# A change to a kernel

A Trainium2 kernel in Tile. Each change is traced through the code before it is run; then its result is given, and at the end why.

## The inputs

From the reference program:

~~~python
kernel_name = 'mk_conv_attn_hybrid_d2_conv_nchw384_2a8d00'
~~~

The reference program's inputs, by name, type and shape:

~~~text
x: float32 [8, 384, 32, 32]
L0_conv_qkv_w: float32 [384, 1152]
L0_conv_qkv_b: float32 [1152]
L0_conv_proj_w: float32 [384, 384]
L0_conv_proj_b: float32 [384]
L0_conv_mlp_w1: float32 [2, 192]
L0_conv_mlp_b1: float32 [192]
L0_conv_mlp_w2: float32 [192, 8]
L0_conv_mlp_b2: float32 [8]
L1_attn_qkv_w: float32 [1152, 384]
L1_attn_proj_w: float32 [384, 384]
L1_attn_proj_b: float32 [384]
L1_ffn_W1: float32 [1536, 384]
L1_ffn_b1: float32 [1536]
L1_ffn_W2: float32 [384, 1536]
L1_ffn_b2: float32 [384]
~~~

## The kernel

This version passes the check below. Parts that the changes do not touch are left out, as marked.

~~~python
from contextlib import ExitStack
import concourse.bass as bass
import concourse.tile as tile
from concourse import bass_isa, mybir
from concourse._compat import with_exitstack
from concourse.bass import ts
from concourse.masks import make_identity
F32 = mybir.dt.float32
F32R = mybir.dt.float32r
AF = mybir.ActivationFunctionType
ALU = mybir.AluOpType
AX = mybir.AxisListType
PSUM = bass.MemoryType.PSUM
DRAM = bass.MemoryType.DRAM
P = 128
QP = P // 2
B, C, IH, IW = 8, 384, 32, 32
N = IH * IW
KC = C // P
MT = N // P
HALF = 512
NH = N // HALF
H0, D0 = 8, 48
S0 = 64
NP0 = H0 // 2
NF0 = NP0 - 1
FR = D0 // NF0
HID = 192
HC = HID // 2
RW = 2 * IW - 1
NREL = RW * RW
QROWS = P // IW
GW = 2 * IH - QROWS
GROUPS = 32
H1, D1 = 6, 64
NP1 = H1 // 2
FF = 4 * C
FC = FF // P
NG = 5
# ... lines 40 to 43 left out
class _Later:
    def __init__(self):
        self.due = []
    def after(self, steps, work):
        self.due.append([steps, work])
    def step(self):
        for d in self.due:
            d[0] -= 1
        ready = [d for d in self.due if d[0] <= 0]
        self.due = [d for d in self.due if d[0] > 0]
        for d in ready:
# ... lines 55 to 58 left out
def _pipeline(units, first, second):
    held = []
    for u in units:
        held.append((u, first(u)))
        if len(held) > LAG:
            second(*held.pop(0))
    for h in held:
        second(*h)
class _Shared:
    def __init__(self, tc, ctx):
        nc = tc.nc
        self.pool = ctx.enter_context(tc.tile_pool(name="s_pool", bufs=1))
        self.ps = ctx.enter_context(tc.tile_pool(name="s_ps", bufs=4, space=PSUM))
        self.rsqrt = self.pool.tile([P, 1], F32, tag="rsqrt", name="rsqrt")
        nc.gpsimd.memset(self.rsqrt, -0.5)
        self.ones = self.pool.tile([P, P], F32, tag="ones", name="ones")
        nc.gpsimd.memset(self.ones, 1.0)
    def mm2(self, name):
        return self.ps.tile([P, NH, HALF], F32, tag="p", name=name)
    def image(self, name):
# ... lines 79 to 135 stand in the diff
    kept = keep.enter_context(tc.tile_pool(name="a_kept", bufs=1, side="right"))
    with ExitStack() as ctx:
        const = ctx.enter_context(tc.tile_pool(name="a_const", bufs=1))
        qkp = ctx.enter_context(tc.tile_pool(name="a_qk", bufs=NP0))
        ep = ctx.enter_context(tc.tile_pool(name="a_e", bufs=9))
        small = ctx.enter_context(tc.tile_pool(name="a_small", bufs=2))
        dram = keep.enter_context(tc.tile_pool(name="a_dram", bufs=2, space=DRAM))
        mm2 = shared.mm2
        rsqrt = shared.rsqrt
        def etile(name, shape=(P, N)):
            return ep.tile(list(shape), F32, tag="e", name=name)
        def flat2(t):
            return t.rearrange("p h q -> p (h q)")
        later = _Later()
        over = kept.tile([P, 1], F32, tag="over", name="over")
        nc.gpsimd.memset(over, -1.0)
        SP = S0 - D0
        v = const.tile([P, MT, H0, S0], F32, tag="v", name="v")
        nc.gpsimd.memset(v, 1.0)
        def backwards(last, *dims):
            dims = [(1, n) if isinstance(n, int) else n for n in dims]
            return bass.AP(last.tensor, last.offset, [last.ap[0]] + [[-s, n] for s, n in dims])
        QT, QN = 32, 2 * HALF
        rel = etile("rel")
        w1 = const.tile([P, HID], F32, tag="w1", name="w1")
        b1 = const.tile([HC, 2], F32, tag="b1", name="b1")
        w2 = const.tile([HC, 2, QT], F32, tag="w2", name="w2")
        b2 = const.tile([P, 1], F32, tag="b2", name="b2")
        nc.vector.memset(rel, 0.0)
        nc.vector.memset(w2, 0.0)
        nc.vector.memset(b2, 0.0)
        for g in range(P // QT):
            at = g * QN
# ... lines 169 to 181 stand in the diff
            for k in range(KC):
                nc.sync.dma_start(t[:, k], x[b, ts(k, P)].rearrange("p h w -> p (h w)"))
            return t
        first = load(0)
        grow = const.tile([P, H0, GW, IW], F32, tag="grow", name="grow")
        assert FR == S0 - D0
        both = shared.weights("w0")
        wqk = both[:, 0 : KC * 2 * C].rearrange(
            "p (k s h d) -> p k s h d", k=KC, s=2, d=S0
        )
        wv = both[:, KC * 2 * C :].rearrange("p (k c) -> p k c", k=KC)
        bqk = const.tile([P, 2, NF0], F32, tag="bqk", name="bqk")
        bv = const.tile([P, C], F32, tag="bv", name="bv")
        wp = kept.tile([P, NF0, C], F32, tag="wp", name="wp")
        wl = kept.tile([P, C], F32, tag="wl", name="wl")
        bp = kept.tile([P, KC], F32, tag="bp", name="bp")
        nc.gpsimd.memset(wl, 0.0)
        qkv_w, qkv_b = ins["L0_conv_qkv_w"], ins["L0_conv_qkv_b"]
        raw = grow.rearrange("p h w x -> p (h w x)")[:, 0 : KC * 2 * C].rearrange(
            "p (k s c) -> p k s c", k=KC, s=2
        )
        nc.sync.dma_start(
# ... lines 204 to 209 stand in the diff
                nc.vector.tensor_copy(
                    wqk[:, :, s, :, 0:D0],
                    raw[:, :, s, 0:whole].rearrange("p k (h d) -> p k h d", d=D0),
                )
                for j in range(2):
                    at = whole + j * D0
                    nc.vector.tensor_copy(
                        wqk[:, :, s, j::2, D0:S0],
                        raw[:, :, s, at : at + D0].rearrange("p k (c d) -> p k c d", d=FR),
                    )
        def load_bias_qk():
            with nc.allow_non_contiguous_dma(reason="a bias, once"):
                for j in range(2):
                    for row, n, at, step in (
                        (j * S0, D0, j * D0, 2 * D0),
# ... lines 225 to 239 stand in the diff
                for row, n, at, step in (
# ... lines 241 to 255 stand in the diff
            hids = {}
            for k in range(2):
                for a in range(2):
                    ph = mm2(f"ph{r}{k}{a}")
                    for i in range(2):
                        g = 2 * a + i
                        nc.tensor.matmul(
                            ph[0:HC, i], w1[g * QT : g * QT + 2, ts(k, HC)],
                            rel[g * QT : g * QT + 2, ts(r, HALF)], start=True, stop=True,
                        )
                    hid = etile(f"hid{r}{k}{a}", (HC, 2, HALF))
                    nc.scalar.activation(
                        hid.rearrange("p i q -> p (i q)"), ph[0:HC].rearrange("p i q -> p (i q)"),
                        AF.Gelu, bias=b1[:, k : k + 1],
                    )
                    hids[k, a] = hid
            return hids
        tiny = const.tile([P, 2], F32, tag="tiny", name="tiny")
        nc.gpsimd.memset(tiny, 0.0)
        def table_part(r, hids):
            pb = mm2(f"pb{r}")
            for k in range(2):
                for g in range(P // QT):
                    nc.tensor.matmul(
                        pb[ts(g, QT), 0], w2[:, k, :], hids[k, g // 2][:, g % 2],
                        start=(k == 0), stop=(k == 1),
                    )
            part = etile(f"part{r}", (P, HALF))
            nc.vector.tensor_scalar_add(backwards(part[:, HALF - 1 : HALF], HALF), pb[:, 0], b2)
            for g in range(P // QT):
                at = g * QN + r * HALF
                n = min(HALF, NREL - at)
                nc.sync.dma_start(
                    table[:, NREL - at - n : NREL - at],
                    part[g * QT : g * QT + H0, HALF - n : HALF],
                )
        def grow_load(h, c, staged):
            run = (WR - 1) * RW + IW
            wide = oT[:, staged, 0 : WR * RW] if staged else etile(f"wide{h}_{c}", (P, WR * RW))
            for dy in range(QROWS):
                src = table[h : h + 1, :]
                at = src.offset + NREL - 1 - (WR * (c + 1) + QROWS - 2 - dy) * RW - 2 * (IW - 1)
                nc.sync.dma_start(
                    wide[ts(dy, IW), 0:run], bass.AP(src.tensor, at, [[1, IW], [1, run]])
                )
            return wide
        def grow_turn(h, c, wide):
            last = (WR - 1) * RW + IW - 1
            turned = backwards(wide[:, last : last + 1], (RW, WR), IW)
            if c % 2 == 0:
                nc.scalar.copy(grow[:, h, ts(c, WR), :], turned)
            else:
                nc.vector.tensor_copy(grow[:, h, ts(c, WR), :], turned)
        def group_norm(b, xn):
            stats = small.tile([P, KC, NH, 6], F32, tag="gst", name=f"gst{b}")
            there = dram.tile([C, NH * 6], F32, tag="there", name=f"there{b}")
            back = dram.tile([C, 2], F32, tag="back", name=f"back{b}")
# ... lines 313 to 319 left out
            def gather():
                with nc.allow_non_contiguous_dma(reason="statistics"):
# ... lines 322 to 329 left out
            def scatter():
# ... lines 331 to 336 left out
                nc.gpsimd.tensor_copy(of, mv.unsqueeze(1).to_broadcast([GROUPS, C // GROUPS, 2]))
                with nc.allow_non_contiguous_dma(reason="statistics"):
# ... lines 339 to 351 left out
        def project_qk(b, xn):
            qk = {
                pair: qkp.tile([P, 2, N], F32, tag="qk", name=f"qk{b}_{pair}") for pair in range(NP0)
            }
            for pair in range(NF0):
                t = qk[pair]
                for s in range(2):
                    pq = mm2(f"pq{b}_{pair}_{s}")
# ... lines 360 to 369 left out
                    bias = bqk[:, s, pair : pair + 1]
                    if s == 0:
                        nc.vector.tensor_scalar(
                            t[:, s], flat2(pq), bias, D0**-0.5, ALU.add, ALU.mult
                        )
                    else:
                        nc.scalar.activation(t[:, s], flat2(pq), AF.Identity, bias=bias)
                    later.step()
                for j in range(2):
                    nc.sync.dma_start(
                        qk[NF0][j * S0 + pair * FR : j * S0 + (pair + 1) * FR],
                        t[j * S0 + D0 : (j + 1) * S0],
                    )
            return qk
        def project_v(b, xn):
            for m2 in range(MT // 2):
                pv = mm2(f"pv{b}_{m2}")
                for i in range(2):
                    for k in range(KC):
                        nc.tensor.matmul(
                            pv[:, i, 0:C], xn[:, k, ts(2 * m2 + i, P)], wv[:, k, :],
                            start=(k == 0), stop=(k == KC - 1),
                        )
                for i in range(2):
                    nc.vector.tensor_add(
                        v[:, 2 * m2 + i, :, SP:S0],
                        pv[:, i, 0:C].rearrange("p (h d) -> p h d", d=D0),
                        bv.rearrange("p (h d) -> p h d", d=D0),
                    )
                later.step()
        acc = {}
        def scores(b, qk, u, weigh):
            pair, h, m2 = u
            s = [mm2(f"s{b}_{pair}_{h}_{m2}_{j}") for j in range(2)]
            for i in range(2):
                for c in range(2):
                    for j in range(2):
                        rows = slice(j * S0, j * S0 + D0)
# ... lines 408 to 412 left out
            w0 = GW - IH - QROWS * 2 * m2 + h * IH // NH
            es = []
            for j in range(2):
                e = etile(f"e{b}_{pair}_{h}_{m2}_{j}")
                near = grow[:, 2 * pair + j, w0, 0:1]
                nc.vector.tensor_add(
                    e.rearrange("p (i q) -> p i q", i=2), s[j],
                    bass.AP(near.tensor, near.offset, [near.ap[0], [-QROWS * IW, 2], [1, HALF]]),
                )
                nc.scalar.activation(e, e, AF.Exp)
                es.append(e)
# ... lines 424 to 426 left out
        def weigh(b, u, es):
            pair, h, m2 = u
            if m2 == 0:
                acc[b, pair] = mm2(f"o{b}_{pair}_{h}")
            po = acc[b, pair]
            for i in range(2):
                for r in range(2):
                    keys = ts(r, QP)
                    for j in range(2):
                        nc.tensor.matmul(
                            po[ts(j, S0), r], v[keys, 2 * m2 + i, 2 * pair + j, :],
# ... lines 438 to 449 left out
        def divide(b, pair):
            o = oT[:, pair]
            sd = dram.tile([2, N], F32, tag="sd", name=f"sd{b}_{pair}")
            rd = dram.tile([2, N], F32, tag="rd", name=f"rd{b}_{pair}")
            mine = sums[:, b, pair]
            inv = kept.tile([P, 2 * N // P], F32, tag="inv", name=f"inv{b}_{pair}", bufs=2)
            for j in range(2):
                nc.sync.dma_start(sd[j : j + 1], oT[j * S0 : j * S0 + 1, pair])
            with nc.allow_non_contiguous_dma(reason="sums"):
                nc.sync.dma_start(mine, sd.rearrange("j (p c) -> (j p) c", c=2 * N // P))
                nc.gpsimd.tensor_tensor(inv, mine, over.to_broadcast([P, 2 * N // P]), ALU.pow)
                nc.sync.dma_start(rd.rearrange("j (p c) -> (j p) c", c=2 * N // P), inv)
            rb = []
            def spread():
                rb.append(kept.tile([P, N], F32, tag="rb", name=f"rb{b}_{pair}"))
                for j in range(2):
                    nc.sync.dma_start(rb[0][ts(j, S0)], rd[j].partition_broadcast(S0))
                later.after(2, multiply)
            def multiply():
                nc.gpsimd.tensor_mul(o, o, rb[0])
                if b == B - 1:
                    if pair < NF0:
                        for j in range(2):
                            nc.gpsimd.memset(oT[j * S0 : j * S0 + SP, pair], 0.0)
                elif pair == NF0:
                    for c in range(NF0):
                        for j in range(2):
                            row = j * S0 + SP + c * FR
                            nc.sync.dma_start(
                                oT[j * S0 : j * S0 + SP, c], oT[row : row + FR, pair]
                            )
            later.after(2 if pair == NF0 else 3, spread)
        pps = {}
        def products(b, m, pairs):
            if (b, m) not in pps:
                pps[b, m] = mm2(f"pp{b}_{m}")
            for k in pairs:
                for h in range(NH):
                    nc.tensor.matmul(
                        pps[b, m][:, h], (wp[:, k] if k < NF0 else wl)[:, ts(m, P)],
                        oT[:, k, ts(h, HALF)],
                        start=(k == 0), stop=(k == (NF0 if b == B - 1 else NF0 - 1)),
                    )
        def residuals(b, temp):
            res = []
            for m in range(KC):
                res.append(temp(f"res{b}_{m}"))
                nc.sync.dma_start(res[m], x[b, ts(m, P)].rearrange("p h w -> p (h w)"))
            return res
        def project_out(b, res, pairs):
            for m in range(KC):
                products(b, m, pairs)
                nc.vector.scalar_tensor_tensor(
                    res[m], flat2(pps[b, m]), bp[:, m : m + 1], res[m], ALU.add, ALU.add
                )
                nc.sync.dma_start(x1[b][ts(m, P), :], res[m])
        units = [
# ... lines 507 to 523 stand in the diff
            for _ in range(n):
                part = parts.pop(0)
                waiting.append((*part, grow_load(*part, staged)))
        def grow_turns(n):
# ... lines 528 to 541 stand in the diff
                done = held.pop(0) if len(held) == LAG else None
                held.append(
                    (u, scores(b, qk, u, lambda: weigh(b, *done) if done else None))
                )
                if i == (8 if b == 0 else 1) and b + 1 < B:
                    xn = load(b + 1)
                    for at, stage in zip((5, 6, 7, 10, 13), group_norm(b + 1, xn)):
                        later.after(at, stage)
# ... lines 550 to 556 stand in the diff
            if b + 1 < B:
                qk = project_qk(b + 1, xn)
            for done in held:
                finish = weigh(b, *done)
                if finish is not None:
                    finish()
            if b + 1 < B:
                project_v(b + 1, xn)
        for m in range(KC):
            products(B - 1, m, range(NF0))
        later.finish()
    def load_rest(temp):
        rest.extend(residuals(B - 1, temp))
    def finish():
        project_out(B - 1, rest, range(NF0, NP0))
        keep.close()
    rest = []
    return load_rest, finish
def _range_check(tc, sums, flag, temp):
    nc = tc.nc
    every = sums.rearrange("p b n c -> p (b n c)")
    good, bad = [], []
    def over():
        good.append(temp("good"))
# ... lines 581 to 583 left out
    def worst():
        nc.vector.tensor_scalar(good[0], good[0], -1.0, 1.0, ALU.mult, ALU.add)
        bad.extend((temp("bad"), temp("worst")))
# ... lines 587 to 594 left out
def _layer0_shifted(tc, ins, x1):
    nc = tc.nc
    x = ins["x"]
    with ExitStack() as ctx:
        const = ctx.enter_context(tc.tile_pool(name="g_const", bufs=1))
# ... lines 600 to 604 left out
        nc.sync.dma_start(gmat, ins["gmat"].rearrange("(k p) c -> p k c", p=P))
        wqk = const.tile([P, KC, 2, H0, S0], F32, tag="wqk", name="wqk")
        wv = const.tile([P, KC, C], F32, tag="wv", name="wv")
        bqk = const.tile([P, 2, NP0], F32, tag="bqk", name="bqk")
        bv = const.tile([P, C], F32, tag="bv", name="bv")
        wp = const.tile([P, NP0, C], F32, tag="wp", name="wp")
        bp = const.tile([P, KC], F32, tag="bp", name="bp")
# ... lines 612 to 614 left out
        qkv_w, qkv_b = ins["L0_conv_qkv_w"], ins["L0_conv_qkv_b"]
        for k in range(KC):
            for s in range(2):
                nc.sync.dma_start(
                    wqk[:, k, s, :, 0:D0],
                    qkv_w[ts(k, P), ts(s, C)].rearrange("p (h d) -> p h d", d=D0),
                )
        nc.sync.dma_start(wv, qkv_w[:, 2 * C : 3 * C].rearrange("(k p) c -> p k c", p=P))
        nc.sync.dma_start(bv, qkv_b[2 * C : 3 * C].partition_broadcast(P))
        for h in range(H0):
            rows = slice((h % 2) * S0, (h % 2) * S0 + D0)
            for s in range(2):
                at = s * C + h * D0
                nc.sync.dma_start(bqk[rows, s, h // 2 : h // 2 + 1], qkv_b[at : at + D0].unsqueeze(1))
            nc.sync.dma_start(wp[rows, h // 2, :], ins["L0_conv_proj_w"][ts(h, D0), :])
        with nc.allow_non_contiguous_dma(reason="a bias, once"):
            nc.sync.dma_start(bp, ins["L0_conv_proj_b"].rearrange("(k p) -> p k", p=P))
        grow = const.tile([P, H0, GW, IW], F32, tag="grow", name="grow")
        _relative_bias(tc, ins, grow)
        xp = ctx.enter_context(tc.tile_pool(name="g_x", bufs=1))
        one = ctx.enter_context(tc.tile_pool(name="g_one", bufs=1))
        two = ctx.enter_context(tc.tile_pool(name="g_two", bufs=2))
        sp = ctx.enter_context(tc.tile_pool(name="g_s", bufs=4))
        small = ctx.enter_context(tc.tile_pool(name="g_small", bufs=4))
        ps_s = ctx.enter_context(tc.tile_pool(name="g_ps_s", bufs=2, space=PSUM))
        ps_t = ctx.enter_context(tc.tile_pool(name="g_ps_t", bufs=2, space=PSUM))
        ps_m = ctx.enter_context(tc.tile_pool(name="g_ps_m", bufs=2, space=PSUM))
        v = one.tile([P, MT, H0, S0], F32, tag="v", name="v")
# ... lines 643 to 645 left out
        def load(b):
            t = xp.tile([P, KC, N], F32, tag="x", name="x")
            nc.sync.dma_start(t, x[bass.ds(b, 1)].rearrange("o (k p) h w -> p (o k) (h w)", p=P))
            return t
        def group_norm(b, xt, xn):
# ... lines 651 to 656 left out
            pm = mm(f"gm")
            for m in range(KC):
                for k in range(KC):
                    nc.tensor.matmul(
                        pm[:, m : m + 1], gmat[:, k, ts(m, P)], mv[:, k, 0:1],
# ... lines 662 to 664 left out
            nc.vector.tensor_copy(gmean, pm[:, 0:KC])
# ... lines 666 to 677 left out
            nc.scalar.activation(rstd, pv[:, 0:KC], AF.Sqrt, bias=gn_eps)
            nc.vector.reciprocal(rstd, rstd)
            for k in range(KC):
                nc.vector.tensor_scalar(
                    xn[:, k, :], xt[:, k, :], gmean[:, k : k + 1], rstd[:, k : k + 1],
                    ALU.subtract, ALU.mult,
                )
        def project_v(b, xn):
            for mt in range(MT):
                pv = mm(f"pv{mt}")
                for k in range(KC):
                    nc.tensor.matmul(
                        pv[:, 0:C], xn[:, k, ts(mt, P)], wv[:, k, :],
                        start=(k == 0), stop=(k == KC - 1),
                    )
                nc.vector.tensor_add(
                    v[:, mt, :, 0:D0],
                    pv[:, 0:C].rearrange("p (h d) -> p h d", d=D0),
                    bv.rearrange("p (h d) -> p h d", d=D0),
                )
        def project_qk(b, pair, xn):
            qk = two.tile([P, 2, N], F32, tag="qk", name=f"qk{pair}")
            for s in range(2):
                for h in range(NH):
# ... lines 702 to 709 left out
                    bias = bqk[:, s, pair : pair + 1]
                    if s == 0:
                        nc.vector.tensor_scalar(
                            qk[:, s, ts(h, HALF)], pq, bias, D0**-0.5, ALU.add, ALU.mult
                        )
                    else:
                        nc.scalar.activation(qk[:, s, ts(h, HALF)], pq, AF.Identity, bias=bias)
            return qk
        def batch(b, xt):
            xn = one.tile([P, KC, N], F32, tag="xn", name=f"xn")
            group_norm(b, xt, xn)
            project_v(b, xn)
            oT = one.tile([P, NP0, N], F32, tag="oT", name=f"oT")
            qks, pts = {}, {}
            def scores(u):
# ... lines 725 to 730 left out
                rows = slice(j * S0, j * S0 + D0)
                s = ps_s.tile([P, N], F32, tag="s", name="s" + name)
# ... lines 733 to 737 left out
                e = sp.tile([P, N], F32, tag="e", name="e" + name)
                mx = small.tile([P, 1], F32, tag="mx", name="mx" + name)
                w0 = GW - IH - QROWS * t
                nc.vector.tensor_tensor_reduce(
                    out=e, in0=s, in1=grow[:, h, w0 : w0 + IH, :].rearrange("p w c -> p (w c)"),
                    scale=1.0, scalar=-3.4e38, op0=ALU.add, op1=ALU.max, accum_out=mx,
# ... lines 744 to 747 left out
                nc.scalar.activation(e, e, AF.Exp, bias=nmx, accum_out=den)
# ... lines 749 to 752 left out
            def weigh(u, e):
# ... lines 754 to 770 left out
                rows = slice(j * S0, (j + 1) * S0)
# ... lines 772 to 783 left out
            for h in range(NH):
                for m in range(KC):
# ... lines 786 to 792 left out
                    nc.vector.scalar_tensor_tensor(xs, pp, bp[:, m : m + 1], xs, ALU.add, ALU.add)
# ... lines 794 to 796 left out
def _relative_bias(tc, ins, grow):
    nc = tc.nc
    with ExitStack() as ctx:
        once = ctx.enter_context(tc.tile_pool(name="r_once", bufs=1))
        pool = ctx.enter_context(tc.tile_pool(name="r_pool", bufs=2))
        psum = ctx.enter_context(tc.tile_pool(name="r_psum", bufs=2, space=PSUM))
        dram = ctx.enter_context(tc.tile_pool(name="r_dram", bufs=1, space=DRAM))
        rel = once.tile([2, NREL], F32, tag="rel", name="rel")
        w1 = once.tile([2, HID], F32, tag="w1", name="w1")
        b1 = once.tile([HC, 2], F32, tag="b1", name="b1")
        w2 = once.tile([HC, 2, H0], F32, tag="w2", name="w2")
        b2 = once.tile([H0, 1], F32, tag="b2", name="b2")
        nc.sync.dma_start(rel, ins["rel"])
        nc.sync.dma_start(w1, ins["L0_conv_mlp_w1"])
        with nc.allow_non_contiguous_dma(reason="a bias, once"):
# ... lines 812 to 815 left out
        for at in range(0, NREL, HALF):
# ... lines 817 to 833 left out
        for h in range(H0):
# ... lines 835 to 841 left out
            last = wide[:, GW - 1, IW - 1 : IW]
# ... lines 843 to 845 left out
def _layer1(tc, ins, x1, out, shared, start, before=None, check=None):
    nc = tc.nc
    with ExitStack() as ctx:
        def pool(name, bufs):
            return ctx.enter_context(tc.tile_pool(name=name, bufs=bufs, reuse_waits="tile"))
# ... lines 851 to 853 left out
        work = pool("b_work", 16)
        small = pool("b_small", 2)
        dram = ctx.enter_context(tc.tile_pool(name="b_dram", bufs=2, space=DRAM))
        later = _Later()
        mm2 = shared.mm2
        rsqrt, ones = shared.rsqrt, shared.ones
        def wtile(name, shape=(P, N)):
            return work.tile(list(shape), F32, tag="w", name=name)
        def flat2(t):
            return t.rearrange("p h q -> p (h q)")
        def load(b):
            if b % 2 == 0:
                t = shared.image(f"bx{b}")
            else:
                t = xp.tile([P, KC, N], F32, tag="x", name=f"bx{b}")
            nc.sync.dma_start(t, x1[b].rearrange("(k p) n -> p k n", p=P))
            return t
# ... lines 871 to 882 left out
        wqkv, first = start.wqkv, start.image
        wp = chunked("L1_attn_proj_wT", C)
        bp = per_partition("L1_attn_proj_b")
        b1 = per_partition("L1_ffn_b1")
        b2 = per_partition("L1_ffn_b2")
        wide = room = w1 = w2 = None
        def rest_of_pools():
# ... lines 890 to 895 left out
            w2 = room.tile([P, FC, C], F32R, tag="w2", name="w2")
        tiny = const.tile([P, 2], F32, tag="tiny", name="tiny")
        nc.gpsimd.memset(tiny, 0.0)
        heads = const.tile([P, 32], F32, tag="heads", name="heads")
# ... lines 900 to 926 left out
        def token_stats(name, c):
            nc.gpsimd.tensor_scalar(c, c, 1.0 / C, 1.0, ALU.mult, ALU.mult)
            mean, var = c[:, 0], c[:, 1]
# ... lines 930 to 934 left out
        def project_qk(b, pair, s, xt, dst, sq, step=True):
# ... lines 936 to 942 left out
            def take():
                t = qkp.tile([P, N], F32, tag="qk", name=f"qk{b}_{pair}_{s}")
                if s == 0:
                    nc.vector.tensor_copy(t, flat2(pq))
                else:
                    nc.vector.tensor_copy(
                        t.rearrange("c (m p) -> c p m", m=MT),
                        flat2(pq).rearrange("c (p m) -> c p m", m=MT),
                    )
                dst[pair, s] = t
                q = wtile(f"qsq{b}_{pair}_{s}")
                nc.scalar.activation(q, flat2(pq), AF.Square)
                sq[pair, s] = q
# ... lines 956 to 1020 left out
        def sign_weights(name, weights, chunks, size):
            raw = []
            mine = small.tile([P, NG], F32, tag="mine", name=f"mine{name}")
            mean = small.tile([P, NG], F32, tag="mean", name=f"mean{name}")
            def load():
                for g in range(NG):
                    raw.append(wtile(f"raw{name}{g}", (P, chunks, size)))
                    nc.sync.dma_start(
                        raw[g], ins[name].rearrange("(k p) c -> p k c", p=P)[:, :, ts(g, size)]
                    )
            def total(g):
                nc.vector.tensor_reduce(mine[:, g : g + 1], raw[g], AX.XY, ALU.add)
            def means():
                pm = mm2(f"gm{name}")
                nc.tensor.matmul(pm[:, 0, 0:NG], ones, mine, start=True, stop=True)
                nc.vector.tensor_scalar_mul(mean, pm[:, 0, 0:NG], -1.0 / (size * chunks * P))
# ... lines 1037 to 1088 left out
        def weigh(b, oT, u, es):
# ... lines 1090 to 1093 left out
            for i in range(2):
                for r in range(2):
                    keys = ts(r, QP)
                    for j in range(2):
                        at = pair * P + j * D1
# ... lines 1099 to 1159 left out
        def store(b, xt, k):
            nc.sync.dma_start(out[b, ts(k, P)].rearrange("p h w -> p (h w)"), xt[:, k])
        def layer_norm(b, xt, c):
            high = wide.tile([P, KC, N], F32R, tag="o", name=f"un{b}")
            parts = []
# ... lines 1165 to 1169 left out
            shift, scale = wtile(f"ls{b}"), wtile(f"lc{b}")
# ... lines 1171 to 1190 left out
            return parts, finish
        def largest(name, parts):
            mine = small.tile([P, 1], F32, tag="qm", name="qm" + name)
            nc.vector.tensor_reduce(mine, parts, AX.X, ALU.max)
# ... lines 1195 to 1201 left out
        def evict(y, py, bias, parts, m, engine):
            if engine is nc.scalar:
                nc.scalar.activation(y, flat2(py), AF.Identity, bias=bias[:, m : m + 1])
            else:
                nc.vector.tensor_scalar_add(y, flat2(py), bias[:, m : m + 1])
            nc.vector.tensor_reduce(
                parts[:, m : m + 1], y, AX.X, ALU.max, apply_absolute_value=True
            )
        def feed_forward_1(b, un, between):
            y1, py = [], {}
            parts = small.tile([P, FC], F32, tag="parts1", name=f"parts1_{b}")
            def products(m, k):
                if k == 0:
                    py[m] = mm2(f"y1p{b}_{m}")
# ... lines 1216 to 1224 left out
            for m in range(FC):
# ... lines 1226 to 1229 left out
                evict(y, py[m], b1, parts, m, nc.scalar)
                y1.append(y)
                later.step()
                if m == 4:
                    between()
            top = largest(f"1_{b}", parts)
            quant_scale(top)
            return y1, top
        class Supply:
            def __init__(self, b, ys, r):
                self.b, self.ys, self.r = b, ys, r
                self.parts = {}
            def gelu(self, k):
                if k < FC:
                    nc.scalar.activation(self.ys[k], self.ys[k], AF.Gelu, scale=self.r)
            def split(self, k):
# ... lines 1246 to 1248 left out
                high = work.tile([P, N], F32R, tag="w", name=f"hy{self.b}_{k}")
                low = work.tile([P, N], F32R, tag="w", name=f"ly{self.b}_{k}")
                nc.vector.tensor_scalar_min(high, y, QTOP)
                nc.vector.scalar_tensor_tensor(
                    low, y, QTOP, high.bitcast(F32), ALU.min, ALU.subtract
                )
                self.parts[k] = high, low
        def feed_forward_2(b, supply, between, xt):
            py = [mm2(f"y2p{b}_{m}") for m in range(KC)]
            def products(k, m):
                for i in range(2):
                    for h in range(NH):
                        nc.tensor.matmul(
                            py[m][:, h], w2[:, k, ts(m, P)], supply.parts[k][i][:, ts(h, HALF)],
                            start=(k == 0 and i == 0), stop=(k == FC - 1 and i == 1),
                        )
            for k in range(FC):
# ... lines 1266 to 1271 left out
                later.step()
# ... lines 1273 to 1275 left out
            nc.scalar.activation(tiny[:, 1:2], tiny[:, 0:1], AF.Exp)
            y2 = wide.tile([P, KC, N], F32, tag="o", name=f"y2_{b}")
            parts = small.tile([P, KC], F32, tag="parts2", name=f"parts2_{b}")
            for m in range(KC):
                evict(y2[:, m], py[m], b2, parts, m, nc.vector if m == 1 else nc.scalar)
            top = largest(f"2_{b}", parts)
            def add(k):
# ... lines 1283 to 1288 left out
                store(b, xt, k)
            for k in range(KC):
                later.after(k + 1, lambda k=k: add(k))
        def head_rows(b):
            return dram.tile([NP1, 8, HALF], F32, tag="hs", name=f"hd{b}")
        def attention_inputs(b, xt, rest=()):
# ... lines 1295 to 1307 left out
            for work in rest:
                work()
                later.step()
# ... lines 1311 to 1319 left out
        xt = first
        for name, weights, shape, at, totals, means, signs in (
            ("L1_ffn_W1T", lambda: w1, (KC, FF // NG), 2, (5, 5, 5, 6, 6), 8, (9, 9, 9, 10, 10)),
            ("L1_ffn_W2T", lambda: w2, (FC, C // NG), 7, (10, 11, 12, 13, 14), 16, (17, 18, 19, 22, 23)),
        ):
            stages = sign_weights(name, weights, *shape)
            later.after(at, stages[0])
            later.after(means, stages[2])
            for g in range(NG):
                later.after(totals[g], lambda g=g, stages=stages: stages[1](g))
                later.after(signs[g], lambda g=g, stages=stages: stages[3](g))
        later.after(1, rest_of_pools)
        qk, kc = attention_inputs(0, xt)
        behind = None
        for b in range(B):
# ... lines 1335 to 1337 left out
            if b == 1 and check is not None:
                for i, stage in enumerate(check(wtile)):
                    later.after(2 * i + 5, stage)
            held = []
            for i, u in enumerate(units):
                done = held.pop(0) if len(held) == LAG else None
                held.append(
# ... lines 1345 to 1348 left out
                later.step()
                if i == 3:
# ... lines 1351 to 1353 left out
                    oT = wide.tile([P, KC, N], F32, tag="o", name=f"oT{b}")
                    ahead = load(b + 1) if more else None
            if not more:
# ... lines 1357 to 1359 left out
                later.finish()
                project_out(b, oT, xt, lambda m: store(b, xt, m))
                break
            if not ffn:
                def last(i, b=b, oT=oT, held=held):
# ... lines 1365 to 1367 left out
                nqk, nkc = attention_inputs(b + 1, ahead, [lambda: last(0), lambda: last(1)])
                behind = lambda b=b, oT=oT, xt=xt: project_out(
                    b, oT, xt, lambda m: store(b, xt, m)
                )
            else:
# ... lines 1373 to 1385 left out
                project_out(b, oT, xt, lambda m: fsq.append(square(f"f{b}", xt, m)))
# ... lines 1387 to 1393 left out
                take = project(1, 1, step=False)
                normal()
                take()
# ... lines 1397 to 1403 left out
                take = project(2, 0, step=False)
                supply.split(0)
                take()
                project(2, 1)
                def between_2(k):
                    if k == 0:
                        head_sums(b + 1, 2, sq, d)
                        normalise(2, 6, 3)
                    elif k == 4:
                        token_stats(f"a{b + 1}", tk)
                    elif k > 4 and (k - 5) % 2 == 0:
                        scale_v(tk, (k - 5) // 2)
                feed_forward_2(b, supply, between_2, xt)
            xt, qk, kc = ahead, nqk, nkc
@with_exitstack
# ... lines 1419 to 1431 stand in the diff
        )
    out_of_range = tc.nc.values_load(flag[0:1, 0:1])
    with tc.If(out_of_range > 0):
# ... lines 1435 to 1446 stand in the diff
    "L0_conv_mlp_b1", "L0_conv_mlp_w2", "L0_conv_mlp_b2", "L1_attn_proj_b", "L1_ffn_b1", "L1_ffn_b2",
]
_TRANSPOSED = ["L1_attn_qkv_w", "L1_attn_proj_w", "L1_ffn_W1", "L1_ffn_W2"]
def _constants(np):
    axis = np.arange(-(IH - 1), IH, dtype=np.float32) / np.float32(IH - 1)
    rel = np.stack([np.repeat(axis, RW), np.tile(axis, RW)])
    group = np.arange(C) // (C // GROUPS)
    gmat = np.where(group[:, None] == group[None, :], np.float32(GROUPS / C), np.float32(0))
    return {"rel": rel.astype(np.float32), "gmat": gmat.astype(np.float32)}
def kernel(**inputs):
    import numpy as _np
    import concourse.bacc as _bacc
    import concourse.tile as _tile
    from concourse import mybir as _mybir
    from concourse.bass_utils import run_bass_kernel_spmd as _run
# ... lines 1462 to 1472 left out
    out = nc.dram_tensor("out_0_dram", (B, C, IH, IW), F32, kind="ExternalOutput").ap()
# ... lines 1474 to 1477 left out
~~~

## The check

Each version is built for the chip and then run in the instruction-level simulator with its race detector on. The run must end, and the outputs must be finite and agree with the reference within bounds. A version can fail by a data race, a semaphore race, a deadlock, NaN or inf, wrong values, a read of memory that it has not written, or a refusal by the build. The simulator fills memory that was never written with NaN and refuses most reads of bytes that still belong to an earlier tile. Tile gives a tile its slot at its first write; tiles of one tag take their slots in the order in which the code first writes them, while other ready work may be reordered; a deadlock over slots is found when the kernel is built. The race detector takes semaphore waits and drains, with what follows from them, as order. Queue order serves between TensorE's matmuls and transposes, except in the row-tile case below; on another engine it does not order a compute instruction's write after an earlier compute instruction's read, whatever the distance. It also counts as data races, when nothing orders them, two engines on one PSUM bank and 32-partition quadrant, reads included; two matmuls from different row tiles of one tiling mode into one bank and quadrant; and two Pool instructions in which different Q7 cores both read or both write the same 16 partitions, the cores being counted from each operand's start partition. A wait on an engine's compute instruction covers its earlier compute instructions. Most reads of SBUF or PSUM bytes last written under another tensor's name are refused, padding included.

## Change 1, to the kernel above

~~~diff
--- before.py
+++ after.py
@@ -79,57 +79,54 @@
         return self.pool.tile([P, KC, N], F32, tag="x", name=name)
     def weights(self, name):
         return self.pool.tile([P, KC * 3 * C], F32, tag="w", name=name)
-class _Start:
-    def __init__(self, tc, ins, x1, shared):
-        self.nc, self.ins, self.x1, self.shared = tc.nc, ins, x1, shared
-    def load_weights(self):
-        self.wqkv = self.shared.weights("wqkv").rearrange("p (k c) -> p k c", k=KC)
-        self.nc.sync.dma_start(
-            self.wqkv, self.ins["L1_attn_qkv_wT"].rearrange("(k p) c -> p k c", p=P)
+class _Weights:
+    def __init__(self, tc, ins, ready, shared):
+        self.nc, self.ins, self.ready, self.shared = tc.nc, ins, ready, shared
+    def load(self, here, mean):
+        self.w = here.rearrange("p (k c) -> p k c", k=KC)
+        self.mean = mean
+        self.nc.scalar.dma_start(
+            self.w, self.ins["L1_attn_qkv_wT"].rearrange("(k p) c -> p k c", p=P)
         )
-    def load_image(self):
-        self.image = self.shared.image("bx0")
-        self.nc.sync.dma_start(self.image, self.x1[0].rearrange("(k p) n -> p k n", p=P))
-    def means(self, temp, at, n):
-        nc = self.nc
-        pm = self.shared.mm2(f"cm{at}")
-        for h in range(-(-n // HALF)):
-            w = min(HALF, n - h * HALF)
-            for k in range(KC):
-                cols = slice(at + h * HALF, at + h * HALF + w)
-                nc.tensor.matmul(
-                    pm[:, h, :w], self.shared.ones, self.wqkv[:, k, cols],
-                    start=(k == 0), stop=(k == KC - 1),
-                )
-        self.mean = temp(f"cmean{at}")
-        nc.scalar.activation(
-            self.mean[:, :n], pm.rearrange("p h q -> p (h q)")[:, :n], AF.Copy, scale=1.0 / C
-        )
-    def subtract(self, at, n):
-        for k in range(KC):
-            w = self.wqkv[:, k, at : at + n]
-            self.nc.gpsimd.tensor_sub(w, w, self.mean[:, :n])
+    def means(self):
+        self.sums = []
+        for at in range(0, 3 * C, 2 * HALF):
+            pm = self.shared.mm2(f"cm{at}")
+            n = min(2 * HALF, 3 * C - at)
+            for h in range(-(-n // HALF)):
+                w = min(HALF, n - h * HALF)
+                for k in range(KC):
+                    cols = slice(at + h * HALF, at + h * HALF + w)
+                    self.nc.tensor.matmul(
+                        pm[:, h, :w], self.shared.ones, self.w[:, k, cols],
+                        start=(k == 0), stop=(k == KC - 1),
+                    )
+            self.sums.append((at, n, pm.rearrange("p h q -> p (h q)")))
+    def take(self):
+        for at, n, pm in self.sums:
+            self.nc.vector.tensor_scalar_mul(self.mean[:, at : at + n], pm[:, :n], 1.0 / C)
+    def subtract(self, k):
+        self.nc.gpsimd.tensor_sub(self.w[:, k], self.w[:, k], self.mean)
     def heads(self, k):
         nc = self.nc
-        w = self.wqkv[:, k, 0 : 2 * C].rearrange("p (h d) -> p h d", d=D1)
+        w = self.w[:, k, 0 : 2 * C].rearrange("p (h d) -> p h d", d=D1)
         hm = self.shared.pool.tile([P, 2 * H1], F32, tag="hm", name=f"hm{k}")
         nc.vector.tensor_reduce(hm, w, AX.X, ALU.add)
         nc.gpsimd.tensor_scalar(hm, hm, 1.0 / D1, 1.0, ALU.mult, ALU.mult)
         nc.gpsimd.tensor_sub(w, w, hm.unsqueeze(2).to_broadcast([P, 2 * H1, D1]))
-    def stages(self, temp):
-        first, rest = (0, 2 * HALF), (2 * HALF, 3 * C - 2 * HALF)
-        return [
-            (5, self.load_weights),
-            (6, self.load_image),
-            (10, lambda: self.means(temp, *first)),
-            (11, lambda: self.subtract(*first)),
-            (12, lambda: self.means(temp, *rest)),
-            (14, lambda: self.subtract(*rest)),
-            (19, lambda: self.heads(0)),
-            (21, lambda: self.heads(1)),
-            (23, lambda: self.heads(2)),
-        ]
-def _layer0(tc, ins, x1, sums, shared, beside):
+    def store(self):
+        self.nc.sync.dma_start(self.ready, self.w.rearrange("p k c -> p (k c)"))
+class _Start:
+    def __init__(self, tc, ready, x1, shared):
+        self.nc, self.ready, self.x1, self.shared = tc.nc, ready, x1, shared
+    def load_weights(self):
+        w = self.shared.weights("wqkv")
+        self.nc.sync.dma_start(w, self.ready)
+        self.wqkv = w.rearrange("p (k c) -> p k c", k=KC)
+    def load_image(self):
+        self.image = self.shared.image("bx0")
+        self.nc.sync.dma_start(self.image, self.x1[0].rearrange("(k p) n -> p k n", p=P))
+def _layer0(tc, ins, x1, sums, shared, weights, beside):
     nc = tc.nc
     x = ins["x"]
     keep = ExitStack()
@@ -169,13 +166,14 @@
             n = min(QN, NREL - at)
             nc.scalar.dma_start(rel[g * QT : g * QT + 2, 0:n], ins["rel"][:, at : at + n])
             nc.scalar.dma_start(w1[g * QT : g * QT + 2], ins["L0_conv_mlp_w1"])
-        with nc.allow_non_contiguous_dma(reason="a bias, once"):
-            nc.scalar.dma_start(b1, ins["L0_conv_mlp_b1"].rearrange("(k p) -> p k", p=HC))
-            nc.scalar.dma_start(
-                w2[:, :, 0:H0], ins["L0_conv_mlp_w2"].rearrange("(k p) h -> p k h", p=HC)
-            )
-        for g in range(P // QT):
-            nc.scalar.dma_start(b2[g * QT : g * QT + H0], ins["L0_conv_mlp_b2"].unsqueeze(1))
+        def load_hidden_rest():
+            with nc.allow_non_contiguous_dma(reason="a bias, once"):
+                nc.sync.dma_start(b1, ins["L0_conv_mlp_b1"].rearrange("(k p) -> p k", p=HC))
+                nc.sync.dma_start(
+                    w2[:, :, 0:H0], ins["L0_conv_mlp_w2"].rearrange("(k p) h -> p k h", p=HC)
+                )
+            for g in range(P // QT):
+                nc.sync.dma_start(b2[g * QT : g * QT + H0], ins["L0_conv_mlp_b2"].unsqueeze(1))
         table = dram.tile([H0, NREL], F32, tag="table", name="table", bufs=1)
         def load(b):
             t = shared.image(f"xn{b}")
@@ -204,6 +202,9 @@
             raw.rearrange("p k s c -> p k (s c)"),
             qkv_w[:, 0 : 2 * C].rearrange("(k p) c -> p k c", p=P),
         )
+        load_hidden_rest()
+        late = grow[:, H0 - 3 :].rearrange("p h w x -> p (h w x)")
+        weights.load(late[:, GW * IW : GW * IW + KC * 3 * C], late[:, 0 : 3 * C])
         def place_weights_qk():
             whole = 2 * NF0 * D0
             for s in range(2):
@@ -225,15 +226,15 @@
                         (j * S0 + D0, FR, (2 * NF0 + j) * D0, FR),
                     ):
                         for s in range(2):
-                            nc.sync.dma_start(
+                            nc.scalar.dma_start(
                                 bqk[row : row + n, s],
                                 bass.AP(
                                     qkv_b.tensor, qkv_b.offset + s * C + at, [[1, n], [step, NF0]]
                                 ),
                             )
         def load_weights_v_out():
-            nc.sync.dma_start(wv, qkv_w[:, 2 * C : 3 * C].rearrange("(k p) c -> p k c", p=P))
-            nc.sync.dma_start(bv, qkv_b[2 * C : 3 * C].partition_broadcast(P))
+            nc.scalar.dma_start(wv, qkv_w[:, 2 * C : 3 * C].rearrange("(k p) c -> p k c", p=P))
+            nc.scalar.dma_start(bv, qkv_b[2 * C : 3 * C].partition_broadcast(P))
             pw = ins["L0_conv_proj_w"]
             for j in range(2):
                 last = (2 * NF0 + j) * D0
@@ -241,15 +242,15 @@
                     (j * S0 + SP, D0, j * D0, 2 * D0),
                     (j * S0, FR, last, FR),
                 ):
-                    nc.sync.dma_start(
+                    nc.scalar.dma_start(
                         wp[row : row + n],
                         bass.AP(
                             pw.tensor, pw.offset + at * C, [[C, n], [step * C, NF0], [1, C]]
                         ),
                     )
-                nc.sync.dma_start(wl[j * S0 + SP : (j + 1) * S0], pw[last : last + D0])
+                nc.scalar.dma_start(wl[j * S0 + SP : (j + 1) * S0], pw[last : last + D0])
             with nc.allow_non_contiguous_dma(reason="a bias, once"):
-                nc.sync.dma_start(bp, ins["L0_conv_proj_b"].rearrange("(k p) -> p k", p=P))
+                nc.scalar.dma_start(bp, ins["L0_conv_proj_b"].rearrange("(k p) -> p k", p=P))
         oT = kept.tile([P, NP0, N], F32, tag="oT", name="oT")
         WR = GW // 4
         def hidden(r):
@@ -507,17 +508,24 @@
             (pair, h, m2) for pair in range(NP0) for h in range(NH) for m2 in range(MT // 2)
         ]
         stages = group_norm(0, first)
+        nc.scalar.activation(tiny[:, 1:2], tiny[:, 0:1], AF.Gelu)
         for stage in stages[:3]:
             stage()
         place_weights_qk()
         hids = [hidden(r) for r in range(2)]
+        weights.means()
         stages[3]()
+        table_part(0, hids[0])
+        table_part(1, hids[1])
+        nc.scalar.activation(tiny[:, 1:2], tiny[:, 0:1], AF.Exp)
         load_bias_qk()
+        load_weights_v_out()
         stages[4](nc.vector)
-        load_weights_v_out()
-        table_part(0, hids[0])
-        later.after(1, lambda: table_part(1, hids[1]))
-        nc.scalar.activation(tiny[:, 1:2], tiny[:, 0:1], AF.Exp)
+        weights.take()
+        for i in range(KC):
+            later.after(i + 1, lambda i=i: weights.subtract(i))
+            later.after(i + 4, lambda i=i: weights.heads(i))
+        later.after(KC + 5, weights.store)
         parts = [(h, c) for h in range(H0) for c in range(4)]
         waiting = []
         def grow_loads(n, staged=None):
@@ -528,14 +536,16 @@
             for _ in range(n):
                 grow_turn(*waiting.pop(0))
         for i, n in enumerate((3, 3, 3, 3, 2, 2, 2, 2)):
-            later.after(i + 3 + (i > 3), lambda n=n: grow_turns(n))
-            later.after(i + 2, lambda n=n: grow_loads(n))
-        for i in range(len(parts) - 20):
+            later.after(i + 2 + (i > 3), lambda n=n: grow_turns(n))
+            if i == 0:
+                grow_loads(n)
+            else:
+                later.after(i, lambda n=n: grow_loads(n))
+        for i in range(4 * H0 - 20):
             later.after(i + 11, lambda: grow_turns(1))
             later.after(i + 8, lambda i=i: grow_loads(1, 1 + i % NF0))
         qk = project_qk(0, first)
         project_v(0, first)
-        with_last = beside(etile)
         for b in range(B):
             held = []
             for i, u in enumerate(units):
@@ -550,7 +560,7 @@
                 if i == 3 and b > 0:
                     project_out(b - 1, residuals(b - 1, etile), range(NF0))
                 if b == B - 1:
-                    for at, work in with_last:
+                    for at, work in beside:
                         if at == i:
                             work()
                 later.step()
@@ -1419,13 +1429,17 @@
 def tile_conv_attn_hybrid(ctx: ExitStack, tc: tile.TileContext, ins, out):
     dram = ctx.enter_context(tc.tile_pool(name="x1", bufs=1, space=DRAM))
     x1 = dram.tile([B, C, N], F32, tag="x1", name="x1")
+    ready = dram.tile([P, KC * 3 * C], F32, tag="ready", name="ready")
     state = ctx.enter_context(tc.tile_pool(name="state", bufs=1))
     flag = state.tile([P, 1], mybir.dt.int32, tag="flag", name="flag")
     sums = state.tile([P, B, NP0, 2 * N // P], F32, tag="sums", name="sums")
     with ExitStack() as main, tc.manual_schedule():
         shared = _Shared(tc, main)
-        start = _Start(tc, ins, x1, shared)
-        before = _layer0(tc, ins, x1, sums, shared, start.stages)
+        start = _Start(tc, ready, x1, shared)
+        before = _layer0(
+            tc, ins, x1, sums, shared, _Weights(tc, ins, ready, shared),
+            [(5, start.load_weights), (6, start.load_image)],
+        )
         _layer1(
             tc, ins, x1, out, shared, start, before,
             lambda temp: _range_check(tc, sums, flag, lambda name: temp(name, (P, HALF))),
@@ -1435,12 +1449,9 @@
         _layer0_shifted(tc, ins, x1)
         with ExitStack() as again, tc.manual_schedule():
             shared = _Shared(tc, again)
-            start = _Start(tc, ins, x1, shared)
-            late = again.enter_context(tc.tile_pool(name="late", bufs=2))
-            for _, stage in start.stages(
-                lambda name: late.tile([P, N], F32, tag="t", name=name)
-            ):
-                stage()
+            start = _Start(tc, ready, x1, shared)
+            start.load_weights()
+            start.load_image()
             _layer1(tc, ins, x1, out, shared, start)
 _AS_IS = [
     "x", "L0_conv_qkv_w", "L0_conv_qkv_b", "L0_conv_proj_w", "L0_conv_proj_b", "L0_conv_mlp_w1",
~~~

### Trace

1. The diff, hunk by hunk.
 - Hunk 1: `_Start` is split. `_Weights` loads `L1_attn_qkv_wT` into a borrowed region, forms column means in two `mm2` tiles (PSUM tag "p"), subtracts on Pool, centres heads through tag "hm", and stores to DRAM `ready`. `_Start` reloads tag "w" from `ready`, and tag "x" from `x1[0]`.
 - Hunk 2: `b1`, `w2`, `b2` loads become `load_hidden_rest` on sync.
 - Hunk 3: it is called after the raw qk load; `late` is a view of `grow[:, H0-3:]`, and `weights.load` gets two slices.
 - Hunks 4 and 5: bias, v and output weight loads move to the scalar queue.
 - Hunk 6: a Gelu write of `tiny`, means, both table parts early, take, and the later-steps.
 - Hunk 7: grow turns and loads start earlier; `4 * H0 - 20`.
 - Hunk 8: `beside` is a list.
 - Hunks 9 and 10: DRAM `ready`; both paths pass it; the "late" pool goes.

2. Do the borrowed slices fit and stay apart? GW = 2·32 − 4 = 60, so a head of `grow` is 60·32 = 1920 floats. `late` has 3·1920 = 5760. The weights take 1920 up to 1920 + 3·1152 = 5376, and the mean takes 0 to 1152. They are disjoint and inside. `raw` takes `grow` floats 0 to 2304, while `late` starts at 5·1920 = 9600. No overlap.

3. Who else writes heads 5 to 7, and when? `parts` counts four chunks a head, so head 5 is part 20. The first loop turns 3+3+3+3+2+2+2+2 = 20 parts, 0 to 19, which are heads 0 to 4. Part 20 is turned by `later.after(i + 11, ...)` with i=0, at step 11. The borrowed region is used by `subtract` at steps 1, 2, 3, by `heads` at 4, 5, 6, and by `store` at KC + 5 = 8. So the store is traced before the first overwrite, at step 11. The write-after-read of the store DMA lies within one tile, `grow`, so the framework sees the overlap and adds the wait. Scores with pair 2 or 3 start at unit 16, after project_qk's 6 steps and project_v's 4, thus after step 26. Part 31 is turned at step 22. Closed.

4. Is `raw` still being read when head 0 is turned earlier? The first turn is now at step 2. `place_weights_qk()` is traced before any step, and its reads are in the tile's history. The overwrite waits for them.

5. Load and turn order. `grow_loads(3)` runs at once, so `parts` falls from 32 to 29, and `len(parts) - 20` would have given 9; `4 * H0 - 20` gives 12. The sum 20 + 12 = 32 agrees. Turns fall at 2, 3, 4, 5, 7, 8, 9, 10, and loads at 0, 1, ..., 7. In step 2 the turn for i=0 is registered before the load for i=2, so `waiting` goes 6, 3, 6. Step 6 has a load only: 4+2 = 6. Step 7: 6−2+2 = 6. Does every turn pop a loaded part? Step 10 pops parts 18 and 19, and step 11 pops 20, loaded at step 8. Yes.

6. Tag "e", 9 slots. `rel` plus 8 hidden tiles make 9. `part0` takes the slot of `rel`, whose last reader is a matmul of `hidden(1)`. `part1` takes one of r=0's hidden tiles, whose last readers are the matmuls of `table_part(0)`, already ahead. The wide tiles hold at most 6 at once, and step 10 turns the last unstaged one before the first score tiles. No slot cycle is visible. The group-norm lines are left out; their stages 0 to 3 keep their place relative to the hidden tiles.

7. Staged tiles reuse `oT[:, 1 + i % 3]`. Load i=3 falls at step 11, where turn i=0 is also due and was registered first. For slot 1 the last is i=9, turned at step 20, which is unit 9; pair 1's first accumulation ends only after unit 11. These numbers are not altered.

8. PSUM tag "p": 4 slots of two banks, 8 banks in all. `means` opens cm0 and cm1024, held until `take()`. Then pb0 and pb1 open, which makes exactly four. The hidden tiles before them are freed by Gelu reads, which need only `b1` and an "e" slot. pb0 is freed by Vector's `tensor_scalar_add`, ahead of `take` on Vector, and needs matmuls over `hids` and `w2`, `b2` and an "e" slot. Could Vector stand at pb1 while pb1 needs a slot held by cm? No: the fourth slot comes from the last hidden tile. The first projection then takes pb0's slot. No cycle in the printed lines.

9. Bounds of the means. at=0: n=1024, h=0 and 1 with w=512, both banks fully written. at=1024: n = 3456/3 − 1024 = 128, one h, w=128, and the read is `pm[:, :128]`, all written. Each matmul is 512 fp32 or fewer, one bank, as the Trainium skill's PSUM page requires. Each group starts its own bank, so one group's first flag cannot clear another's bits. `take` reads PSUM on Vector with one tensor input, legal. `subtract` and the Pool parts of `heads` touch only SBUF.

10. Values. All three column subtractions precede `heads(0)` at step 4, and the means were taken before any subtraction. The mean over 384 rows is the ones product times 1/C. The centring by head follows, over columns 0 to 768 = 12·64. This is the removed arithmetic in the same order. `hm` has one slot, and each new one waits for the last Pool read.

11. First reads. `b1`, `w2`, `b2` are loaded by `load_hidden_rest()` before `hidden`; the `w2` and `b2` memsets precede their DMAs in trace order, so the rows left at zero stay written. `bqk`, `wv`, `bv` are loaded before `project_qk` and `project_v`. Scalar-queue DMAs are HWDGE copies without a cast, legal by the DMA page of the Trainium skill, and their completion is waited for by semaphore, not by queue. `tiny` is zeroed by Pool before the Gelu, and no printed line in this layer reads column 1.

12. The table must be complete before the immediate `grow_loads(3)`. Both `table_part` calls are traced earlier, so the DRAM dependency is recorded.

13. `ready`: [128, 3456], stored whole from `self.w`, and reloaded at unit 5 of the last batch into tag "w". The store was traced at step 8 of the first batch. The store and the reload, both on sync, are not ordered by the queue; the dependency on the DRAM tile supplies the wait. `w0`'s last readers, `project_qk` and `project_v` for the last batch, are traced before that batch's units. In the fallback, `ready` belongs to the outer pool and is already filled, and `start.wqkv` and `start.image` are both set. Space: no SBUF tile is added; two `late` tiles disappear.

14. Weighing. No fault follows from the printed lines. The riskiest new access is the weight work inside heads 5 to 7 of `grow`; it is closed by `later.after(KC + 5, weights.store)` at step 8 against `later.after(i + 11, ...)`. Second is the four-slot PSUM hold, which fits exactly. What remains is in left-out group-norm lines. The forecast is a pass.

Verdict before the run: it passes the check (chance of passing: 87 in 100).

### Result

The version passed the check. It also gave the right result on a Trainium2 chip.

## Why change 1 passed

A near version read memory that it had not written, or went out of bounds:

~~~text
RuntimeError: Attempt to read data for sbuf tensor grow_118 (id: 18) accessed memory that's partially uninitialized
~~~

From that version to this one:

~~~diff
--- before.py
+++ after.py
@@ -542,5 +542,5 @@
             else:
                 later.after(i, lambda n=n: grow_loads(n))
-        for i in range(len(parts) - 20):
+        for i in range(4 * H0 - 20):
             later.after(i + 11, lambda: grow_turns(1))
             later.after(i + 8, lambda i=i: grow_loads(1, 1 + i % NF0))
~~~

The easiest break is the number of turns into `grow`. `parts` starts with 32 entries, but `grow_loads(n)` for i == 0 now runs at once and pops 3, leaving 29.

In the near version `range(len(parts) - 20)` is evaluated after that pop and gives 9 trips. Then 20 + 9 = 29 parts are loaded and turned, and chunks 1, 2 and 3 of head 7 never are. `range(4 * H0 - 20)` gives 12, and 20 + 12 = 32.

The message names `grow_118` as "partially uninitialized", which fits. In `late`, the borrowed weights end at float 5376 of 5760. So the last 384 floats of head 7, window rows 48 to 59, were written by nothing. Rows 15 to 47 still held layer 1 weights under the same tensor's name, which that check does not refuse. The first read of the gap is likely the `tensor_add` of pair 3, j=1, h=1, m2=0: w0 = 60 − 32 + 16 = 44, so its first half reads rows 44 to 59 and its second, four rows lower, rows 40 to 55. The message does not name the instruction.

The deciding rule, that unwritten memory may as a rule not be read, comes from the check and the message. The count comes from the code.

The trace in hindsight. The forecast was right. Step 5 decided it: it recounted "`len(parts) - 20` would have given 9; `4 * H0 - 20` gives 12" and "20 + 12 = 32", which is exactly the near version's fault. Step 14 ranked the weight work in heads 5 to 7 as riskier, and step 3 had closed that with the store at step 8 before the first overwrite at step 11. The pass settles the doubts over slots of tag "e" in step 6 and over the four PSUM slots in step 8; both rested partly on left-out group-norm lines.

To carry over. When a change makes one deferred call run immediately, recount each loop bound taken from the length of a list that the call pops, and check that the trips still cover every part of the tile that is read later.
